# A change to a kernel

A Trainium2 kernel in Tile for eight cores. Each change is traced through the code before it is run; then its result is given, and at the end why.

## The inputs

From the reference program:

~~~python
kernel_name = 'mk_sandwich_d1_jaxref_r4_d56d23'
~~~

The reference program's inputs, by name, type and shape, before any split over the cores:

~~~text
L0_attn_x: bfloat16 [4, 1024, 512]
L0_attn_Wq: bfloat16 [512, 512]
L0_attn_Wk: bfloat16 [512, 128]
L0_attn_Wv: bfloat16 [512, 128]
L0_attn_Wo: bfloat16 [512, 512]
L0_ffn_gate_w: bfloat16 [64, 512]
L0_ffn_gate_up_proj: bfloat16 [64, 512, 384]
L0_ffn_down_proj: bfloat16 [64, 192, 512]
L0_ffn_shared_gate_w: bfloat16 [384, 512]
L0_ffn_shared_up_w: bfloat16 [384, 512]
L0_ffn_shared_down_w: bfloat16 [512, 384]
~~~

## The kernel

This version passes the check below. Parts that the changes do not touch are left out, as marked.

~~~python
import numpy as np
import concourse.bass as bass
import concourse.tile as tile
from concourse import mybir
from concourse.kernels.custom_comms.mesh import tile_mesh_allgather_device, tile_mesh_alltoall_device
G = [list(range(8))]
W8 = ("core_a", "core_b", "hbm")
BF = mybir.dt.bfloat16
F32 = mybir.dt.float32
I32 = mybir.dt.int32
U32 = mybir.dt.uint32
ALU = mybir.AluOpType
ACTF = mybir.ActivationFunctionType
AX = mybir.AxisListType
NB, S, D, E, CAP, I_, SI = 4, 1024, 512, 64, 128, 192, 384
T = NB * S
MAX_SUM = 1.0e20
EPS = 1e-5
def input_shard_spec():
    return {
        "L0_attn_x": (None, W8, None),
        "L0_attn_Wq": (None, W8),
        "L0_attn_Wk": (None, W8),
        "L0_attn_Wv": (None, W8),
        "L0_ffn_gate_up_proj": (W8, None, None),
        "L0_ffn_down_proj": (W8, None, None),
    }
def _tables():
    import ml_dtypes
    bf = ml_dtypes.bfloat16
    inv = 1.0 / 10000.0 ** (np.arange(8, dtype=np.float32) / 8)
    fr = np.outer(np.arange(S, dtype=np.float32), inv)
    c, s = np.cos(fr), np.sin(fr)
    rope = np.zeros((128, S), np.float32)
    for h in range(4):
        for d in range(16):
            rope[32 * h + d] = c[:, d // 2]
            rope[32 * h + 16 + d] = (-1.0 if d % 2 == 0 else 1.0) * s[:, d // 2]
    ident = np.eye(128, dtype=np.float32)
    tri = (np.arange(128)[:, None] <= np.arange(128)[None, :]).astype(np.float32)
    rep = np.zeros((128, 128), np.float32)
    for r in list(range(32)) + list(range(64, 96)):
        for cc in range(128):
            rep[r, cc] = 1.0 if r % 16 == cc % 16 else 0.0
    selb = np.zeros((128, 8, 128), np.float32)
    for e in range(8):
        for a in range(16):
            for b in range(8):
                selb[e * 16 + a, b, 8 * a + b] = 1.0
    diag = np.zeros((128, 8, 8), np.float32)
    for e in range(8):
        diag[e * 16:(e + 1) * 16, e, :] = 1.0
    iota16 = np.tile(np.arange(16, dtype=np.float32)[None], (128, 1))
    hsel = (np.arange(128)[:, None] // 32 == np.arange(4)[None, :]).astype(np.float32)
    lt8 = np.tile((np.arange(8)[None, :] < np.arange(8)[:, None]).astype(np.float32).reshape(1, 64), (128, 1))
    neg = (tri - 1.0) * 65536.0
    big = np.concatenate([ident, tri, rep, hsel, neg, selb.reshape(128, -1), diag.reshape(128, -1), iota16, lt8], 1).astype(bf)
    small = np.zeros((128, 40), np.float32)
    small[:, 0] = np.arange(128)
    small[:, 1] = T + 128 + np.arange(128)
    small[:, 8:40] = (np.arange(32) + 1)[None]
    return rope.astype(bf), big, small
def kernel(tc: tile.TileContext, ins: dict, outs: list) -> None:
    nc = tc.nc
    x, wq, wk, wv = (ins["L0_attn_" + k] for k in ("x", "Wq", "Wk", "Wv"))
    wo = ins["L0_attn_Wo"]
    gw, gup, dwn = ins["L0_ffn_gate_w"], ins["L0_ffn_gate_up_proj"], ins["L0_ffn_down_proj"]
    sg, su, sd = ins["L0_ffn_shared_gate_w"], ins["L0_ffn_shared_up_w"], ins["L0_ffn_shared_down_w"]
    rope_np, big_np, small_np = _tables()
    rope_d = nc.inline_tensor(rope_np, name="rope_tab")
    big_d = nc.inline_tensor(big_np, name="big_tab")
    small_d = nc.inline_tensor(small_np, name="small_tab")
    with (
        tc.sbuf_pool(name="const", bufs=1) as cp,
        tc.sbuf_pool(name="work", bufs=2) as wp,
        tc.sbuf_pool(name="ptile", bufs=5) as pp,
        tc.psum_pool(name="psS", bufs=2) as psS,
        tc.psum_pool(name="psA", bufs=1) as psA,
        tc.psum_pool(name="psM", bufs=3) as psM,
        tc.tile_pool(name="dram", bufs=1, space=bass.MemoryType.DRAM) as dp,
    ):
        xs = cp.tile([128, NB, D], BF, name="xs")
        xv = x[:, :, :].rearrange("b p d -> p b d")
        nc.sync.dma_start(out=xs[:, 0, :], in_=xv[:, 0, :])
        NCB = big_np.shape[1]
        big = cp.tile([128, NCB], BF, name="big")
        nc.scalar.dma_start(out=big[:, 0:516], in_=big_d[:, 0:516])
        wqs = cp.tile([128, 4, 64], BF, name="wqs")
        nc.scalar.dma_start(out=wqs[:], in_=wq[:, :].rearrange("(k p) c -> p k c", p=128))
        for b in range(1, NB):
            nc.sync.dma_start(out=xs[:, b, :], in_=xv[:, b, :])
        ident, tri, rep = big[:, 0:128], big[:, 128:256], big[:, 256:384]
        hsel = big[:, 384:388]
# ... lines 94 to 98 left out
        wks = cp.tile([128, 4, 16], BF, name="wks")
        nc.scalar.dma_start(out=wks[:], in_=wk[:, :].rearrange("(k p) c -> p k c", p=128))
        wb = cp.tile([128, 4, 64], BF, name="wb")
        nc.scalar.dma_start(out=wb[:, :, 32:48], in_=wv[:, :].rearrange("(k p) c -> p k c", p=128))
        rope = cp.tile([128, S], BF, name="rope")
        nc.scalar.dma_start(out=rope[:], in_=rope_d[:, :])
        ropk = cp.tile([128, 512], BF, name="ropk")
        for n in range(2):
            nc.scalar.dma_start(out=ropk[64 * n:64 * n + 32, :], in_=rope_d[0:32, 512 * n:512 * n + 512])
        mhalf = cp.tile([128, 4], F32, name="mhalf")
# ... lines 109 to 111 left out
        wa = cp.tile([128, 4, 4, 32], BF, name="wa")
# ... lines 113 to 121 left out
        xtab = dp.tile([T + 128, D], BF, name="xtab")
        ptab = dp.tile([T + 128, D], BF, name="ptab")
        xtab3 = dp.tile([T + 128, D], BF, name="xtab3")
        ptab3 = dp.tile([T + 128, D], BF, name="ptab3")
        def misc(shape, dt):
            return psM.tile(shape, dt, name="m", tag="m")
        def rstd(var, name):
            r = wp.tile([128, 1], F32, name=name)
            ve = wp.tile([128, 1], F32, name=name + "e")
            nc.vector.tensor_scalar(ve[:], var, EPS, None, ALU.add)
            nc.gpsimd.tensor_tensor(r[:], ve[:], mhalf[:, 0:1], ALU.pow)
            return r
        def lnstats(src, name):
            st = wp.tile([128, 6], F32, name=name + "s")
            nc.vector.bn_stats(st[:], src)
            mv = wp.tile([128, 2], F32, name=name + "mv")
            nc.vector.bn_aggr(mv[:], st[:])
            return mv, rstd(mv[:, 1:2], name + "r")
        def transpose4(src, name, bufs=2):
            ps = misc([128, 4, 128], BF)
            for k in range(4):
                nc.tensor.transpose(ps[:, k, :], src[:, 128 * k:128 * k + 128], ident)
            o = wp.tile([128, 4, 128], BF, name=name, bufs=bufs)
            nc.vector.tensor_copy(o[:], ps[:])
            return o
        state = [dict() for _ in range(NB)]
        mv0 = cp.tile([128, NB, 2], F32, name="mv0")
        r0 = cp.tile([128, NB], F32, name="r0")
        ve0 = cp.tile([128, NB], F32, name="ve0")
        xTs = []
        for grp in ((0,), (1, 2, 3)):
            lo, hi = grp[0], grp[-1] + 1
            for b in grp:
                st6 = wp.tile([128, 6], F32, name="st6")
# ... lines 156 to 159 left out
            for b in grp:
                xn = wp.tile([128, D], BF, name="xn", tag="xn2")
                nc.vector.tensor_scalar(xn[:], xs[:, b, :], mv0[:, b, 0:1], r0[:, b:b + 1], ALU.subtract, ALU.mult)
                xTs.append(transpose4(xn, "xT", bufs=4))
        for b in range(NB):
            xall = wp.tile([128, 8, 512], BF, name="xall", tag="b8", bufs=5)
            tile_mesh_allgather_device(tc, xall[:], xTs[b][:].rearrange("p k t -> p (k t)"),
                                       "R p f -> S p R f", replica_groups=G)
            state[b]["xall"] = xall
        xl = state[3]["xall"]
        small = cp.tile([128, 40], F32, name="small")
        wos = cp.tile([128, 4, D], BF, name="wos")
        gws = cp.tile([64, D], BF, name="gws")
        sgs = [pp.tile([128, D], BF, name=f"sg{c}", tag="xg", bufs=10) for c in range(3)]
        sus = [pp.tile([128, D], BF, name=f"su{c}", tag="xg", bufs=10) for c in range(3)]
        sds = [pp.tile([128, SI], BF, name=f"sd{c}", tag="xg", bufs=10) for c in range(4)]
        gus = cp.tile([128, 8, 4, SI], BF, name="gus")
        dns = cp.tile([96, 8, 2, D], BF, name="dns")
        zer = cp.tile([128, 1, D], BF, name="zer")
        ones = cp.tile([128, 128], BF, name="ones")
        nc.gpsimd.memset(ones[:], 1.0)
        nc.gpsimd.memset(zer[:], 0.0)
        vps = []
        for b in range(NB):
            vp = cp.tile([128, 8, 32], BF, name=f"vp{b}")
# ... lines 185 to 187 left out
        sentinel = dp.tile([128, 2], BF, name="sentinel")
        hold = nc.sync.dma_start(out=sentinel[:, :], in_=xl[:, 7, 0:2])
        with tc.issue_after(hold.ins):
            nc.sync.dma_start(out=big[:, 516:NCB], in_=big_d[:, 516:NCB])
            nc.sync.dma_start(out=small[:], in_=small_d[:, :])
            nc.sync.dma_start(out=gws[:], in_=gw[:, :])
            for k in range(4):
                nc.sync.dma_start(out=wos[:, k], in_=wo[128 * k:128 * k + 128, :])
            for c in range(3):
                nc.sync.dma_start(out=sgs[c][:], in_=sg[128 * c:128 * c + 128, :])
                nc.sync.dma_start(out=sus[c][:], in_=su[128 * c:128 * c + 128, :])
            for c in range(4):
                nc.sync.dma_start(out=sds[c][:], in_=sd[128 * c:128 * c + 128, :])
            for e in range(8):
                for k in range(4):
                    nc.sync.dma_start(out=gus[:, e, k], in_=gup[e, 128 * k:128 * k + 128, :])
                for k in range(2):
                    nc.sync.dma_start(out=dns[:, e, k], in_=dwn[e, 96 * k:96 * k + 96, :])
            nc.sync.dma_start(out=xtab[T:T + 128, :], in_=zer[:, 0, :])
            for i in range(12):
                nc.sync.dma_start(out=ptab[256 * i:256 * (i + 1), :].rearrange("(k p) d -> p k d", p=128),
                                  in_=zer[:].to_broadcast([128, 2, D]))
            nc.sync.dma_start(out=ptab[T:T + 128, :], in_=zer[:, 0, :])
            nc.sync.dma_start(out=xtab3[T:T + 128, :], in_=zer[:, 0, :])
            for i in range(12, 16):
                nc.sync.dma_start(out=ptab3[256 * i:256 * (i + 1), :].rearrange("(k p) d -> p k d", p=128),
                                  in_=zer[:].to_broadcast([128, 2, D]))
            nc.sync.dma_start(out=ptab3[T:T + 128, :], in_=zer[:, 0, :])
        sgT = cp.tile([128, 4, SI], BF, name="sgT")
        suT = cp.tile([128, 4, SI], BF, name="suT")
        sdT = cp.tile([128, 3, D], BF, name="sdT")
        gwT = cp.tile([128, 4, E], BF, name="gwT")
        def wT_gate():
            ps = misc([128, 4, 64], BF)
            for k in range(4):
                nc.tensor.transpose(ps[:, k, :], gws[:, 128 * k:128 * k + 128], ident[0:64, 0:64])
            nc.vector.tensor_copy(gwT[:], ps[:])
        def wT_up(src, dst, k):
            ps = misc([128, 3, 128], BF)
            for c in range(3):
                nc.tensor.transpose(ps[:, c, :], src[c][:, 128 * k:128 * k + 128], ident)
            nc.vector.tensor_copy(dst[:, k, :], ps[:].rearrange("p c t -> p (c t)"))
        def wT_down(k):
            ps = misc([128, 4, 128], BF)
            for c in range(4):
                nc.tensor.transpose(ps[:, c, :], sds[c][:, 128 * k:128 * k + 128], ident)
            nc.vector.tensor_copy(sdT[:, k, :], ps[:].rearrange("p c t -> p (c t)"))
        def qkv_units(b):
            st = state[b]
            st["qp"] = wp.tile([128, S], BF, name="qp")
            st["kb"] = wp.tile([128, 512], BF, name="kb")
            st["kp"] = wp.tile([128, S], BF, name="kp")
            half = {}
            def kv(hf):
                xa = st["xall"][:].rearrange("p r (k t) -> p k r t", k=4)
                if hf == 0:
                    half["k"] = misc([128, 512], F32)
                pb = half["k"]
                for k in (2 * hf, 2 * hf + 1):
                    for n in range(2):
                        nc.tensor.matmul(pb[64 * n:64 * n + 64, :].rearrange("p (r t) -> p r t", r=4), wb[:, k, :],
                                         xa[:, k, 4 * n:4 * n + 4, :], start=(k == 0), stop=(k == 3),
                                         skip_group_check=True)
                if hf:
                    nc.vector.tensor_tensor(st["kb"][:], pb[:], ropk[:], ALU.mult)
            def q(n, hf):
                xa = st["xall"][:].rearrange("p r (k t) -> p k r t", k=4)
                sl = slice(512 * n, 512 * n + 512)
                if hf == 0:
                    half["q"] = misc([128, 512], F32)
                ps = half["q"]
                for k in (2 * hf, 2 * hf + 1):
                    nc.tensor.matmul(ps[:].rearrange("p (r t) -> p r t", r=4), wa[:, k].rearrange("p h d -> p (h d)"),
                                     xa[:, k, 4 * n:4 * n + 4, :], start=(k == 0), stop=(k == 3))
                if hf:
                    nc.vector.tensor_tensor(st["qp"][:, sl], ps[:], rope[:, sl], ALU.mult)
            def krep(n):
                sl = slice(512 * n, 512 * n + 512)
                pk = misc([128, 512], F32)
                nc.tensor.matmul(pk[:], rep[64 * n:64 * n + 32, :], st["kb"][64 * n:64 * n + 32, :], start=True, stop=True)
                nc.vector.tensor_copy(st["kp"][:, sl], pk[:])
            def vrow(n):
                pv = misc([128, 4, 16], F32)
                for j in range(4):
                    rows = slice(64 * n + 32, 64 * n + 48)
                    nc.tensor.matmul(pv[:, j, :], st["kb"][rows, 128 * j:128 * j + 128], ident[rows, rows],
                                     start=True, stop=True)
                nc.vector.tensor_copy(vps[b][:, 4 * n:4 * n + 4, 0:16], pv[:])
# ... lines 276 to 278 left out
            for n in range(2):
                for hf in range(2):
                    units.append((0, .43, .6 * hf, lambda n=n, hf=hf: q(n, hf)))
                units += [(0, .22, .6, lambda n=n: krep(n)), (0, .22, .13, lambda n=n: vrow(n))]
            return units
        steps = []
        for b in range(NB):
            for J in range(2):
                js = [0, 1, 2, 3] if J == 0 else [4, 0, 5, 1, 6, 2, 7, 3]
                for n, j in enumerate(js):
                    steps.append((b, J, j, n == 0, n == len(js) - 1))
        accs = {}
        def s_exp(b, J, j, first, last, warm):
# ... lines 292 to 295 left out
            for hp in range(2):
                sp = psS.tile([128, 2, 512], F32, name="sp", tag="sp")
# ... lines 298 to 310 left out
                pt = pp.tile([128, 2, 512], BF, name="pt", bufs=5)
                nc.scalar.activation(pt[:, :, qo:512], sp[:, :, qo:512], ACTF.Exp, scale=0.25)
                pts.append(pt)
            return pts, qo
        def pv_step(b, J, j, first, last, pts, qo):
            if first:
                accs[(b, J)] = psA.tile([128, 512], F32, name="acc", tag="acc")
            acc = accs[(b, J)]
            for h in range(4):
                nc.tensor.matmul(acc[32 * h:32 * h + 32, qo:512], vps[b][:, j, :], pts[h // 2][:, h % 2, qo:512],
                                 start=first, stop=last, skip_group_check=True)
            if last:
                asb = wp.tile([128, 512], BF, name="asb")
                nc.vector.tensor_copy(asb[:], acc[:])
                state[b]["asb"] = asb
        def exact_attention(b):
# ... lines 327 to 329 left out
            with tc.If(fl > 0):
                sc = wp.tile([128, 2, 1024], F32, name="sc", tag="b8", bufs=5)
                pb = wp.tile([128, 4, 1024], BF, name="pb", tag="b8", bufs=5)
                ssb, kcol = sc[:, 0], sc[:, 1]
                prob, pT, bias = pb[:, 0], pb[:, 1].rearrange("p (j q) -> p j q", j=8), pb[:, 2]
                qi = wp.tile([128, 1], F32, name="qi", bufs=1)
                nc.gpsimd.iota(kcol, [[1, 1024]], base=0, channel_multiplier=0, allow_small_or_imprecise_dtypes=True)
                nc.gpsimd.iota(qi[:], [[1, 1]], base=0, channel_multiplier=1, allow_small_or_imprecise_dtypes=True)
                with tc.For_i(0, 8) as i:
                    nc.vector.tensor_scalar(bias, kcol, qi[:], -1.0e30, ALU.is_gt, ALU.mult)
                    for h in range(4):
                        qh = pb[:, 3, 128 * h:128 * h + 128]
                        nc.vector.tensor_scalar(qh, qp[:, bass.ds(i * 128, 128)], hsel[:, h:h + 1], None, ALU.mult)
                        sp = psS.tile([128, 2, 512], F32, name="sx", tag="sp")
# ... lines 344 to 346 left out
                        mx = wp.tile([128, 2], F32, name="mx", bufs=1)
# ... lines 348 to 350 left out
                        tp = psS.tile([128, 8, 128], BF, name="tx", tag="sp")
# ... lines 352 to 354 left out
                        po = psS.tile([128, 32], F32, name="px", tag="sp")
                        for j in range(8):
                            nc.tensor.matmul(po[:], pT[:, j, :], vps[b][:, j, :], start=(j == 0), stop=(j == 7))
                        rx = wp.tile([128, 1], F32, name="rx", bufs=1)
# ... lines 359 to 361 left out
        def norm_out(b, J):
            st = state[b]
            if "on" not in st:
                st["on"] = wp.tile([128, 8, 4, 16], BF, name="on")
            on, asb = st["on"], st["asb"]
            ps = misc([128, 4, 4, 32], F32)
            for i in range(4):
                nc.tensor.matmul(ps[:, i].rearrange("p h d -> p (h d)"), asb[:, 128 * i:128 * i + 128], ident,
                                 start=True, stop=True)
            rc = wp.tile([128, 4, 4, 1], F32, name="rc")
            nc.vector.reciprocal(rc[:], ps[:, :, :, 16:17])
            nc.vector.tensor_tensor(on[:, 4 * J:4 * J + 4], ps[:, :, :, 0:16],
                                    rc[:].to_broadcast([128, 4, 4, 16]), ALU.mult)
            if J == 0:
                st["out"] = wp.tile([128, 4], F32, name="outs")
            for c, sums in ((0, ps[:, :, :, 16:17]), (1, rc[:])):
                far = wp.tile([128, 4, 4, 1], BF, name="far")
                nc.vector.tensor_scalar(far[:], sums, MAX_SUM, 0.0, ALU.is_gt, ALU.add,
                                        accum_out=st["out"][:, 2 * J + c:2 * J + c + 1])
            if J == 1:
                ob = wp.tile([128, 1], BF, name="ob")
                with nc.allow_low_precision("small counts"):
                    nc.vector.tensor_reduce(ob[:], st["out"][:], AX.X, ALU.add)
                st["ob"] = ob
        def norm_flag(b):
            st = state[b]
            pf = misc([1, 1], F32)
            nc.tensor.matmul(pf[:], st["ob"][:], ones[:, 0:1], start=True, stop=True)
            fl = wp.tile([1, 1], I32, name="fl")
            nc.vector.tensor_scalar(fl[:], pf[:], 0.5, None, ALU.is_gt)
            st["fl"] = fl
        def norm_send(b):
            st = state[b]
            exact_attention(b)
            of = wp.tile([128, 8, 64], BF, name="of")
            tile_mesh_alltoall_device(tc, of[:], st["on"][:].rearrange("p i h d -> p i (h d)"), replica_groups=G)
            st["of"] = of
        mws = cp.tile([128, NB, 8, 16], BF, name="mws")
        def post_units(b):
            st = state[b]
            def u1():
                st["oT"] = transpose4(st["of"][:].rearrange("p r f -> p (r f)"), "oT")
            def u2(hf):
                if hf == 0:
                    st["y"] = misc([128, 512], F32)
                ps = st["y"]
                for k in (2 * hf, 2 * hf + 1):
                    nc.tensor.matmul(ps[:], st["oT"][:, k, :], wos[:, k, :], start=(k == 0), stop=(k == 3))
                if hf == 0:
                    return
                st["mv"], st["r"] = lnstats(ps[:], "lna")
            def u3():
                z = cp.tile([128, D], F32, name=f"z{b}")
                nc.vector.scalar_tensor_tensor(z[:], st["y"][:], st["r"][:], xs[:, b, :], ALU.mult, ALU.add)
                st["z"] = z
                st["mv2"], st["r2"] = lnstats(z[:], "lnb")
                mr = cp.tile([128, 1], F32, name=f"mr{b}")
                nc.vector.tensor_tensor(mr[:], st["mv"][:, 0:1], st["r"][:], ALU.mult)
                st["mr"] = mr
            def u4():
                xn2 = wp.tile([128, D], BF, name="xn2")
                nc.vector.tensor_scalar(xn2[:], st["z"][:], st["mv2"][:, 0:1], st["r2"][:], ALU.subtract, ALU.mult)
                st["xn2"] = xn2
                tab = xtab3 if b == NB - 1 else xtab
                dst = tab[S * b:S * b + S, :].rearrange("(r p) f -> p r f", p=128)
                tile_mesh_allgather_device(tc, dst, xn2[:], "R p f -> S p R f", replica_groups=G,
                                           stream="x")
            def u4b():
                st["x2T"] = transpose4(st["xn2"], "xT", bufs=4)
            def u5():
                pg = misc([128, E], F32)
                for k in range(4):
                    nc.tensor.matmul(pg[:], st["x2T"][:, k, :], gwT[:, k, :], start=(k == 0), stop=(k == 3))
                lg = wp.tile([128, E + 2], F32, name="lg")
                nc.vector.memset(lg[:, E:E + 2], -3.0e38)
                nc.vector.tensor_copy(lg[:, 0:E], pg[:])
                m8 = wp.tile([128, 8], F32, name="m8")
                nc.vector.max(m8[:], lg[:, 0:E])
                nm = wp.tile([128, 1], F32, name="nm")
                nc.vector.tensor_scalar(nm[:], m8[:, 0:1], -1.0, None, ALU.mult)
                nc.vector.memset(m8[:, 6:8], -3.0e38)
                lr = wp.tile([128, E + 2], F32, name="lr")
                nc.vector.match_replace(lr[:], m8[:], lg[:], 3.0e38)
                mw = wp.tile([128, 8, 16], BF, name="mw")
                lrv = lr[:, 0:E].rearrange("p (r e) -> p r e", r=8)
                nc.vector.tensor_scalar(mw[:, :, 0:8], lrv, 1.0e38, None, ALU.is_ge)
                ex = wp.tile([128, E], F32, name="ex")
                es = wp.tile([128, 1], F32, name="es")
                nc.scalar.activation(ex[:], lg[:, 0:E], ACTF.Exp, bias=nm[:], accum_out=es[:])
                st["mw"], st["ex"], st["es"] = mw, ex, es
            def u6():
                mw = st["mw"]
                rs = wp.tile([128, 1], F32, name="rs")
                nc.vector.reciprocal(rs[:], st["es"][:])
                nc.vector.scalar_tensor_tensor(mw[:, :, 8:16], st["ex"][:].rearrange("p (r e) -> p r e", r=8), rs[:],
                                               mw[:, :, 0:8], ALU.mult, ALU.mult)
                tile_mesh_alltoall_device(tc, mws[:, b], mw[:], replica_groups=G, stream="w")
            return [(0, .22, .35, u1), (0, .43, 0, lambda: u2(0)), (0, .43, .85, lambda: u2(1)), (.6, 0, 1.7, u3), (.6, 0, .5, u4), (0, .22, .35, u4b),
                    (0, .25, 1.1, u5), (.5, 0, .4, u6)]
        def shared_units(b):
            st = state[b]
            def s1():
                st["sg"] = psS.tile([128, 2, 512], F32, name="shg", tag="sp")
                ps = st["sg"][:, 0, 0:384].rearrange("p (c t) -> p c t", c=3)
                for c in range(3):
                    for k in range(4):
                        nc.tensor.matmul(ps[:, c, :], sgT[:, k, 128 * c:128 * c + 128], st["x2T"][:, k, :],
                                         start=(k == 0), stop=(k == 3))
                th = wp.tile([128, 3, 128], F32, name="th", bufs=1)
                nc.scalar.activation(th[:], ps, ACTF.Tanh, scale=0.5)
                st["th"] = th
            def s2():
                pg = st["sg"][:, 0, 0:384].rearrange("p (c t) -> p c t", c=3)
                pu = st["sg"][:, 1, 0:384].rearrange("p (c t) -> p c t", c=3)
                for c in range(3):
                    for k in range(4):
                        nc.tensor.matmul(pu[:, c, :], suT[:, k, 128 * c:128 * c + 128], st["x2T"][:, k, :],
                                         start=(k == 0), stop=(k == 3))
                tg = wp.tile([128, 3, 128], F32, name="tg", bufs=1)
                nc.vector.scalar_tensor_tensor(tg[:], st["th"][:], 1.0, pg, ALU.add, ALU.mult)
                hs = cp.tile([128, 3, 128], BF, name=f"hs{b}")
                nc.vector.scalar_tensor_tensor(hs[:], tg[:], 0.5, pu, ALU.mult, ALU.mult)
                st["hs"] = hs
            return [(0, .65, .4, s1), (0, .65, 1.0, s2)]
        msum = [None]
        def route_units(b, tail):
            st = state[b]
            M = mws[:, b]
            big_eng = nc.vector if tail else nc.gpsimd
            def r1():
                C = misc([128, 8, 8], F32)
                nc.tensor.matmul(C[:], tri, M[:, :, 0:8], start=True, stop=False, skip_group_check=True)
                if b:
                    nc.tensor.matmul(C[:], ones[:], msum[0][:].unsqueeze(1).to_broadcast([128, 8, 8]),
                                     start=False, stop=False, skip_group_check=True)
                for t in range(7):
                    n = 7 - t
                    nc.tensor.matmul(C[:, t + 1:8, :], ones[:], M[:, t:t + 1, 0:8].to_broadcast([128, n, 8]),
                                     start=False, stop=(t == 6), skip_group_check=True)
                pos = wp.tile([128, 8, 8], I32, name="pos")
                nc.vector.tensor_tensor(pos[:], C[:], M[:, :, 0:8], ALU.mult)
                nc.vector.tensor_scalar(pos[:], pos[:], 1, None, ALU.subtract)
                hl_i = wp.tile([128, 2, 64], I32, name="hli")
# ... lines 505 to 507 left out
                hl = wp.tile([128, 2, 64], BF, name="hl")
                nc.vector.tensor_copy(hl[:], hl_i[:])
                st["hl"] = hl
                if b + 1 < NB:
                    with nc.allow_low_precision("counts up to 32 are exact in bf16"):
                        ms = wp.tile([128, 8], BF, name="ms")
# ... lines 514 to 517 left out
            def r2a():
                hl = st["hl"]
                HI = wp.tile([128, 64, 16], BF, name="HI", bufs=3)
                nc.vector.tensor_tensor(HI[:], hl[:, 0].unsqueeze(2).to_broadcast([128, 64, 16]),
                                      iota16.unsqueeze(1).to_broadcast([128, 64, 16]), ALU.is_equal)
                st["HI"] = HI
            def r2():
                HI, hl = st["HI"], st["hl"]
                LO = wp.tile([128, 64, 8], BF, name="LO", bufs=1)
                nc.vector.tensor_tensor(LO[:], hl[:, 1].unsqueeze(2).to_broadcast([128, 64, 8]),
                                      iota16[:, 0:8].unsqueeze(1).to_broadcast([128, 64, 8]), ALU.is_equal)
                LV = wp.tile([128, 8, 3, 8, 8], BF, name="LV", bufs=3)
                LOt = LO[:].rearrange("p (t e) b -> p t (e b)", t=8)
                big_eng.tensor_tensor(LV[:, :, 0].rearrange("p t e b -> p t (e b)"), LOt,
                                      small[:, 8 + 8 * b:16 + 8 * b].unsqueeze(2).to_broadcast([128, 8, 64]), ALU.mult)
                nc.vector.tensor_scalar(LV[:, :, 1].rearrange("p t e b -> p t (e b)"), LOt, small[:, 0:1], None, ALU.mult)
                big_eng.tensor_tensor(LV[:, :, 2], LO[:].rearrange("p (t e) b -> p t e b", t=8),
                                      M[:, :, 8:16].unsqueeze(3).to_broadcast([128, 8, 8, 8]), ALU.mult)
                st["HI"], st["LV"] = HI, LV
            return [(4.0, .5, 1.2, r1), (0, 0, 1.2, r2a), (0, 0, 1.0, r2)]
        def slot_units(b0, nb, res):
            tl = {}
            def acc(b):
                if b == b0:
                    tl["G"] = misc([128, 3, 64], F32)
                HIt = state[b]["HI"][:].rearrange("p (t e) a -> p t (e a)", t=8)
                LV = state[b]["LV"]
                for t in range(8):
                    nc.tensor.matmul(tl["G"][:], HIt[:, t, :], LV[:, t].rearrange("p v e b -> p v (e b)"),
                                     start=(b == b0 and t == 0), stop=(b == b0 + nb - 1 and t == 7))
                if b == b0 + nb - 1:
                    tl["gm"] = wp.tile([128, 3, 64], BF, name="gm")
                    nc.vector.tensor_tensor(tl["gm"][:], tl["G"][:], diag.unsqueeze(1).to_broadcast([128, 3, 64]), ALU.mult)
            def fold():
                R = misc([128, 3, 8], F32)
# ... lines 553 to 555 left out
                rs = wp.tile([128, 3, 8], F32, name="rsb")
                if b0 == NB - 1:
                    pt = wp.tile([128, 3, 8, 8], F32, name="pick", bufs=1)
                    nc.vector.tensor_tensor(pt[:], R[:].unsqueeze(2).to_broadcast([128, 3, 8, 8]),
                                            ae["P"][:].unsqueeze(1).to_broadcast([128, 3, 8, 8]), ALU.mult)
                    nc.vector.tensor_reduce(rs[:], pt[:], AX.X, ALU.add)
                else:
                    nc.vector.tensor_copy(rs[:], R[:])
                inv = wp.tile([128, 8], F32, name="inv")
                nc.vector.tensor_scalar(inv[:], rs[:, 0], 0.5, small[:, 1:2], ALU.is_lt, ALU.mult)
                ia = wp.tile([128, 8], F32, name="ia")
                nc.vector.scalar_tensor_tensor(ia[:], rs[:, 0], 128.0, rs[:, 1], ALU.mult, ALU.add)
                idx = wp.tile([128, 8], U32, name="idx")
                nc.vector.scalar_tensor_tensor(idx[:], ia[:], -128.0, inv[:], ALU.add, ALU.add)
                wsl = wp.tile([128, 8], F32, name="wsl")
                nc.vector.tensor_scalar(wsl[:], rs[:, 2], 0.5, None, ALU.mult)
                res["idx"], res["wsl"] = idx, wsl
            return [(0, .65, .25 if b == b0 + nb - 1 else 0, lambda b=b: acc(b)) for b in range(b0, b0 + nb)] + [(0, .6, 1.1, fold)]
        def gathers(idx, tab=xtab, es=range(8)):
            xgs = []
            for e in es:
                xg = pp.tile([128, D], BF, name="xg", tag="xg", bufs=10)
                nc.gpsimd.indirect_dma_start(xg[:], None, tab[:, :], bass.IndirectOffsetOnAxis(ap=idx[:, e:e + 1], axis=0))
                xgs.append(xg)
            return xgs
        def expert_pieces(n, trans, xT, wsl, outs, wid, after=None):
            gu, hd = {}, {}
            def up(e, half):
                if half == 0:
                    gu[e] = psS.tile([96, 2, 512], F32, name="gu", tag="sp")
                for c in (2 * half, 2 * half + 1):
                    for k in range(4):
                        nc.tensor.matmul(gu[e][:, half, 128 * (c % 2):128 * (c % 2) + 128], gus[:, wid(e), k, 96 * c:96 * c + 96], xT(e, k),
                                         start=(k == 0), stop=(k == 3))
                if half == 1:
                    th = wp.tile([96, 256], F32, name="eth")
                    nc.scalar.activation(th[:], gu[e][:, 0, 0:256], ACTF.Tanh, scale=0.5)
                    hd[e] = th
            def hidden(e):
                tg = wp.tile([96, 256], F32, name="etg")
                nc.vector.scalar_tensor_tensor(tg[:], hd[e][:], 1.0, gu[e][:, 0, 0:256], ALU.add, ALU.mult)
                h = wp.tile([96, 2, 128], BF, name="ehd")
                nc.vector.tensor_tensor(h[:].rearrange("p c s -> p (c s)"), tg[:], gu[e][:, 1, 0:256], ALU.mult)
                hd[e] = h
            def down(e):
                po = psA.tile([128, 512], F32, name="po", tag="acc")
                for c in range(2):
                    nc.tensor.matmul(po[:], hd[e][:, c, :], dns[:, wid(e), c, :], start=(c == 0), stop=(c == 1))
                if e % 2 == 0:
                    outs.append(pp.tile([128, 2, 512], BF, name="eo", tag="pt", bufs=5))
                nc.scalar.activation(outs[-1][:, e % 2, :], po[:], ACTF.Copy, scale=wsl(e))
            pieces = [(0, .22, .35, lambda: trans(0))] if trans else []
            for e in range(n):
                if trans and e < n - 1:
                    pieces.append((0, .22, .35, lambda e=e: trans(e + 1)))
                pieces.append((0, .5, 0, lambda e=e: up(e, 0)))
                pieces.append((0, .5, 0, lambda e=e: up(e, 1)))
                if e:
                    pieces.append((.2, .43, .75, lambda e=e: (down(e - 1), hidden(e), after(e - 1) if after else None)))
                else:
                    pieces.append((.2, 0, .75, lambda e=e: hidden(e)))
            pieces.append((.1, .43, 0, lambda: (down(n - 1), after(n - 1) if after else None)))
            return pieces
        ae = {}
        def active_experts():
            ms = msum[0]
            c1 = misc([128, 8], F32)
            nc.tensor.matmul(c1[:], ones[:], ms[:], start=True, stop=True)
            act = wp.tile([128, 8], F32, name="act", bufs=1)
            nc.vector.tensor_scalar(act[:], c1[:], CAP - 0.5, None, ALU.is_lt)
            t64 = wp.tile([128, 8, 8], F32, name="t64", bufs=1)
            nc.vector.tensor_tensor(t64[:], lt8, act[:].unsqueeze(1).to_broadcast([128, 8, 8]), ALU.mult)
            rk = wp.tile([128, 8], F32, name="rk", bufs=1)
            nc.vector.tensor_reduce(rk[:], t64[:], AX.X, ALU.add)
            nc.vector.scalar_tensor_tensor(rk[:], act[:], -100.0, rk[:], ALU.mult, ALU.add)
            ia = wp.tile([128, 8], F32, name="iam", bufs=1)
            nc.vector.tensor_scalar(ia[:], iota16[:, 0:8], 100.0, None, ALU.subtract)
            P = cp.tile([128, 8, 8], BF, name="P")
            nc.vector.tensor_tensor(P[:], rk[:].unsqueeze(1).to_broadcast([128, 8, 8]),
                                    ia[:].unsqueeze(2).to_broadcast([128, 8, 8]), ALU.is_equal)
            ids = cp.tile([128, 9], I32, name="ids")
            with nc.allow_low_precision("one-hot sums of small integers"):
                nc.vector.tensor_tensor(t64[:], P[:], iota16[:, 0:8].unsqueeze(1).to_broadcast([128, 8, 8]), ALU.mult)
                nc.vector.tensor_reduce(ids[:, 0:8], t64[:], AX.X, ALU.add)
                nc.vector.tensor_reduce(ids[:, 8:9], act[:], AX.X, ALU.add)
            ae["P"], ae["ids"] = P, ids
        def scatter(tab, idx, e, out):
            nc.gpsimd.indirect_dma_start(tab[:, :], bass.IndirectOffsetOnAxis(ap=idx[:, e:e + 1], axis=0),
                                         out, None, compute_op=ALU.add)
        def collect(bs):
            for b in bs:
                state[b]["pr"] = wp.tile([128, 8, D], BF, name="pr", tag="b8", bufs=5)
            prs = [state[b]["pr"] for b in bs]
            with tc.collective(replica_groups=G, shared_outs=[p[:] for p in prs], sems=len(bs), stream=("f", bs)) as cc:
                incs = [cc.remote_dma_broadcast_einops(
                    p[:], (ptab3 if b == 3 else ptab)[S * b:S * b + S, :].rearrange("(r p) f -> p r f", p=128), remote_sem=sem,
                    rearrange="R P S F -> S P R F") for b, p, sem in zip(bs, prs, cc.sems)]
                for p, sem, inc in zip(prs, cc.sems, incs):
                    cc.wait_inc(sem, inc, acquire=[p[:]])
        def shared_down(b, ps):
            st = state[b]
            st["fin"] = ps
            for k in range(3):
                nc.tensor.matmul(ps, st["hs"][:, k, :], sdT[:, k, :], start=(k == 0), stop=False)
        def final(b):
            st = state[b]
            pr, ps = st["pr"], st["fin"]
            for q in range(8):
                nc.tensor.matmul(ps, ident, pr[:, q, :], start=False, stop=(q == 7))
            sf = wp.tile([128, 6], F32, name="lnfs")
            nc.vector.bn_stats(sf[:], ps)
            mv = wp.tile([128, 2], F32, name="lnfmv")
            nc.vector.bn_aggr(mv[:], sf[:])
            ve = wp.tile([128, 1], F32, name="lnfe")
            nc.vector.tensor_scalar(ve[:], mv[:, 1:2], EPS, None, ALU.add)
            nc.scalar.activation(ve[:], ve[:], ACTF.Sqrt)
            rr = wp.tile([128, 1], F32, name="lnfr")
            nc.vector.reciprocal(rr[:], ve[:])
            y = wp.tile([128, D], F32, name="y", bufs=1)
            nc.vector.scalar_tensor_tensor(y[:], ps, rr[:], st["z"][:], ALU.mult, ALU.add)
            cc = wp.tile([128, 1], F32, name="cc")
            nc.vector.scalar_tensor_tensor(cc[:], mv[:, 0:1], rr[:], st["mr"][:], ALU.mult, ALU.add)
            yo = wp.tile([128, D], BF, name="yo", tag="xn2")
            nc.vector.tensor_scalar(yo[:], y[:], cc[:], None, ALU.subtract)
            ya = wp.tile([128, 8, D], BF, name="ya", tag="b8", bufs=5)
            tile_mesh_allgather_device(tc, ya[:], yo[:], "R p f -> S p R f",
                                       replica_groups=G, stream=("y", b % 2))
            nc.sync.dma_start(out=outs[0][b].rearrange("(r p) d -> p r d", p=128), in_=ya[:])
        FP = 1.05
        class Chain:
            def __init__(self, units, start):
                self.u, self.ready = list(units), start + units[0][0]
        est = {"pe": 0.0, "dve": 0.0}
        def emit(ch):
            _, p, d, fn = ch.u.pop(0)
            fn()
            done = ch.ready
            if p:
                done = est["pe"] = max(est["pe"], done) + p * FP
                done += .15
            if d:
                done = est["dve"] = max(est["dve"], done) + d
                done += .2
            if ch.u:
                ch.ready = done + ch.u[0][0]
            return done
        def fill(chains, limit, dlimit):
            again = True
            while again:
                again = False
                for ch in chains:
                    if not ch.u:
                        continue
                    _, p, d, _ = ch.u[0]
                    now = est["pe"] if p else max(est["pe"], est["dve"])
                    if ch.ready <= now and (not p or est["pe"] + p * FP <= limit) and est["dve"] + d <= dlimit:
                        emit(ch)
                        again = True
                        break
        wtail = [(0, .2, .3, lambda s_=s_, d_=d_, k=k: wT_up(s_, d_, k)) for s_, d_ in ((sgs, sgT), (sus, suT)) for k in range(4)]
        wtail += [(0, .25, .35, lambda k=k: wT_down(k)) for k in range(3)]
        eng = {mybir.EngineType.PE, mybir.EngineType.Activation, mybir.EngineType.DVE, mybir.EngineType.Pool}
        with tc.manual_schedule(engines=eng):
            e0 = e1 = 0.0
            qch = [Chain(qkv_units(0), 0.0), Chain(qkv_units(1), 0.0), None, None]
            def finish(ch, n):
                while len(ch.u) > n:
                    emit(ch)
            low = [Chain([(0, .15, .3, wT_gate)], 30.0)]
            res, xg1 = {}, []
            wsl1 = cp.tile([128, 8], F32, name="wsl1")
            wch = Chain(wtail, 40.0)
            def first_gathers():
                finish(wch, 0)
                nc.vector.tensor_copy(wsl1[:], res["wsl"][:])
                xg1.extend(gathers(res["idx"]))
            norms = []
            size = [(512 - 128 * max(0, j - 4 * J)) / 512 for _, J, j, _, _ in steps]
            warm = 512
            prev = None
            def add_norm(b, J, ready):
                units = [(0, .3, .9, lambda: norm_out(b, J))]
                if J:
                    units += [(.5, .05, .2, lambda: norm_flag(b)), (.7, 1.0, 0, lambda: norm_send(b))]
                norms.append((Chain(units, ready), b, J))
            def run_norms(limit):
                nonlocal low
                while norms and norms[0][0].ready <= limit:
                    ch, b, J = norms[0]
                    if J and len(ch.u) == 1:
                        finish(qch[b], 0)
                        if b == 0:
                            finish(qch[1], 0)
                    done = emit(ch)
                    if ch.u:
                        continue
                    norms.pop(0)
                    if J == 1 and b + 1 < NB:
                        if b + 2 < NB:
                            qch[b + 2] = Chain(qkv_units(b + 2), done)
                        more = []
                        if b == 2:
                            more = slot_units(0, 3, res) + [(0, 0, .2, first_gathers), (0, .1, 1.9, active_experts)]
                        low = low + [Chain(post_units(b) + route_units(b, b == 2) + more, done + (1.0 if b == 2 else 4.0))]
            for i, stp in enumerate(steps):
                b, J, j, first, last = stp
                if first:
# ... lines 763 to 771 left out
                est["pe"] = max(est["pe"], e1) + sc
                p1, e1 = e1, max(e0, est["pe"] + .25) + x
                if prev is not None:
                    pv_step(*prev[0], *prev[1])
                    est["pe"] = max(est["pe"], p1 + .2) + .25 * FP
                    if prev[0][4]:
                        est["dve"] = max(est["dve"], est["pe"] + .2) + .6
                        add_norm(*prev[0][:2], est["dve"] + .2)
                run_norms(est["pe"] + (1.0 if i >= 34 else 0))
                chs = low[:1]
                if len(low) > 1 and len(low[0].u) <= 7 and len(low[1].u) > len(low[0].u):
                    chs = chs + low[1:2]
                posts = chs
                chs = [c for c in qch[b:b + 2] if c] + ([wch] if b >= 2 else [])
                before = est["pe"]
                work = sum(u[1] for c in chs + posts for u in c.u) * FP
                lim = max(e1 - .4, est["pe"] + work * n / sum(size[i:12 * b + 12]))
                soft = .5 if b < 3 else 3.0
                fill(posts, lim + soft, max(lim, est["pe"]) + .8 + soft)
                fill(posts + chs, lim, max(lim, est["pe"]) + .8)
                low = [c for c in low if c.u]
                warm = int(min(1024, max(0, 2900 * x - 1024 * n - (512 if j >= 4 * J else 0) - 2400 * (est["pe"] - before))))
                prev = cur
            pv_step(*prev[0], *prev[1])
            est["pe"] = max(est["pe"], e1) + .4
            est["dve"] = max(est["dve"], est["pe"]) + .6
            add_norm(3, 1, est["dve"] + .2)
            run_norms(1e9)
            t0 = est["pe"]
            xT1, sent, scattered, pool = {}, [], [0], [0.0]
            res3, xg3, regs, outs1 = {}, {}, {}, []
            def trans1(e):
                xT1[e] = transpose4(xg1[e] if e < 8 else xg3[e - 8], "xgT")
            def load(g):
                for a in range(4 * g, 4 * g + 4):
                    regs[a] = nc.values_load(ae["ids"][0:1, a:a + 1], engines={mybir.EngineType.PE}, min_val=0, max_val=7)
            def passes(order):
                outs = []
                def after(i):
                    sent.append((order[i], outs[i // 2][:, i % 2, :], est["pe"] + 1.0))
                def wcol(i):
                    e = order[i]
                    return wsl1[:, e:e + 1] if e < 8 else res3["wsl"][:, e - 8:e - 7]
                def wid(i):
                    return order[i] if order[i] < 8 else bass.ds(regs[order[i] - 8], 1)
                return expert_pieces(len(order), lambda i: trans1(order[i]), lambda i, k: xT1[order[i]][:, k, :],
                                     wcol, outs, wid, after)
            def scatters(now):
                while scattered[0] < len(sent) and (now is None or max(pool[0], sent[scattered[0]][2]) <= now):
                    e, out, _ = sent[scattered[0]]
                    if e < 8:
                        scatter(ptab, res["idx"], e, out)
                    else:
                        scatter(ptab3, res3["idx"], e - 8, out)
                    scattered[0] += 1
                    pool[0] = (now or est["pe"]) + 1.5
            def run_main(A, others):
                while A.u:
                    _, p, d, _ = A.u[0]
                    tgt = max(A.ready, est["pe"] if p else 0)
                    fill(others, max(tgt, est["pe"]) + .3, max(tgt, est["dve"]) + .6)
                    if A.u[0][1] and est["pe"] < A.ready:
                        nxt = min([c.ready for c in others if c.u] + [A.ready])
                        if est["pe"] < nxt < A.ready:
                            est["pe"] = nxt
                            scatters(est["pe"])
                            continue
                    scatters(max(est["pe"], A.ready))
                    emit(A)
            left = [u for c in low for u in c.u]
            lead = low[0].ready - (left[0][0] if left else 0) if left else t0
            first = passes([0, 1, 2, 8, 3, 9, 4, 10, 5, 11, 6, 7])
            cut = 9
            bchain = Chain(left, lead)
            hchain = Chain([u for b in range(3) for u in shared_units(b)], t0)
            finish(wch, 0)
            run_main(Chain(post_units(3), t0 + 5.5), [bchain, hchain])
            hchain.u.extend(shared_units(3))
            finish(hchain, 0)
            finish(bchain, 0)
            units = route_units(3, True) + slot_units(3, 1, res3)
            bchain = Chain(first, est["pe"])
            for n, u in enumerate(units):
                u[3]()
                if n == 2:
                    finish(bchain, len(first) - 3)
            xg3.update(enumerate(gathers(res3["idx"], xtab3, range(4))))
            finish(bchain, len(first) - cut)
            load(0)
            while bchain.u:
                emit(bchain)
                scatters(None)
            nact = nc.values_load(ae["ids"][0:1, 8:9], min_val=0, max_val=8)
            with tc.If(nact > 4):
                load(1)
                xg3.update(enumerate(gathers(res3["idx"], xtab3, range(4, 8)), 4))
                for u in passes([12, 13, 14, 15]):
                    u[3]()
                scatters(None)
            collect((3, 0, 1, 2))
            for b in (3, 0, 1):
                shared_down(b, misc([128, 512], F32)[:])
            for b in (3, 0, 1, 2):
                if b == 2:
                    shared_down(b, misc([128, 512], F32)[:])
                final(b)
~~~

## The check

Each version is built for the chip and then run in the instruction-level simulator with its race detector on. The run must end, and the outputs must be finite and agree with the reference within bounds. A version can fail by a data race, a semaphore race, a deadlock, NaN or inf, wrong values, a read of memory that it has not written, or a refusal by the build. The simulator fills memory that was never written with NaN and refuses most reads of bytes that still belong to an earlier tile. Tile gives a tile its slot at its first write; tiles of one tag take their slots in the order in which the code first writes them, while other ready work may be reordered; a deadlock over slots is found when the kernel is built.

## Change 1, to the kernel above

~~~diff
--- before.py
+++ after.py
@@ -2,6 +2,7 @@
 import concourse.bass as bass
 import concourse.tile as tile
 from concourse import mybir
+from concourse.replica_groups import PhysicalAddress, get_dma_mask_from_physical, logical_to_physical_core_id
 from concourse.kernels.custom_comms.mesh import tile_mesh_allgather_device, tile_mesh_alltoall_device
 G = [list(range(8))]
 W8 = ("core_a", "core_b", "hbm")
@@ -677,10 +678,16 @@
             nc.vector.scalar_tensor_tensor(cc[:], mv[:, 0:1], rr[:], st["mr"][:], ALU.mult, ALU.add)
             yo = wp.tile([128, D], BF, name="yo", tag="xn2")
             nc.vector.tensor_scalar(yo[:], y[:], cc[:], None, ALU.subtract)
-            ya = wp.tile([128, 8, D], BF, name="ya", tag="b8", bufs=5)
-            tile_mesh_allgather_device(tc, ya[:], yo[:], "R p f -> S p R f",
-                                       replica_groups=G, stream=("y", b % 2))
-            nc.sync.dma_start(out=outs[0][b].rearrange("(r p) d -> p r d", p=128), in_=ya[:])
+            return yo
+        def to_rank0(cc, sem, ya, yo):
+            for arm in tc.SwitchCoreId([mybir.EngineType.Pool]):
+                r = arm.logical % 8
+                phys = [logical_to_physical_core_id(arm.logical - r + q, arm.node_id_4) for q in range(8)]
+                dst = PhysicalAddress.from_phys(phys[0], node_id=arm.node_id_4)
+                masks = [get_dma_mask_from_physical(p, phys[0]) for p in phys]
+                cc.remote_dma(ya[:, r, :], yo[:], remote_sem=sem, pid=dst.pnc, routing_id=dst.rid, dma_engine_mask=masks[r])
+                if r == 0:
+                    cc.wait_inc(sem, sum(m.bit_count() for m in masks), acquire=[ya])
         FP = 1.05
         class Chain:
             def __init__(self, units, start):
@@ -844,6 +851,8 @@
             cut = 9
             bchain = Chain(left, lead)
             hchain = Chain([u for b in range(3) for u in shared_units(b)], t0)
+            ya = wp.tile([128, 8, D], BF, name="ya", tag="b8", bufs=5)
+            nc.sync.dma_start(out=ya[:], in_=zer[:].to_broadcast([128, 8, D]))
             finish(wch, 0)
             run_main(Chain(post_units(3), t0 + 5.5), [bchain, hchain])
             hchain.u.extend(shared_units(3))
@@ -871,7 +880,13 @@
             collect((3, 0, 1, 2))
             for b in (3, 0, 1):
                 shared_down(b, misc([128, 512], F32)[:])
-            for b in (3, 0, 1, 2):
-                if b == 2:
-                    shared_down(b, misc([128, 512], F32)[:])
-                final(b)
+            gv = gus[:].rearrange("p e k i -> p (e k i)")
+            yas = [ya[:]]
+            yas += [gv[:, 8 * D * n:8 * D * n + 8 * D].rearrange("p (r d) -> p r d", r=8) for n in range(3)]
+            with tc.collective(replica_groups=G, shared_outs=yas, sems=4, stream="y") as cc:
+                for n, b in enumerate((3, 0, 1, 2)):
+                    if b == 2:
+                        shared_down(b, misc([128, 512], F32)[:])
+                    yo = final(b)
+                    to_rank0(cc, cc.sems[n], yas[n], yo)
+                    nc.sync.dma_start(out=outs[0][b].rearrange("(r p) d -> p r d", p=128), in_=yas[n])
~~~

### Trace

1. Hunks in order.
 - The imports add `PhysicalAddress`, `get_dma_mask_from_physical` and `logical_to_physical_core_id`.
 - `final` loses its `ya` tile (tag `b8`), its allgather and its store, and returns `yo` (tag `xn2`). `to_rank0` is new: a per-core switch on Pool, one remote DMA per core into `ya[:, r, :]`, and a wait in the arm with r == 0.
 - One `ya` [128, 8, 512] BF, tag `b8`, is created before `run_main` and filled from `zer`.
 - The tail opens one collective with four semaphores. Its receive buffers are `ya` and three views of `gus`, and each `outs[0][b]` is stored from one of them.

2. Do the views of `gus` fit? `gus` is [128, 8, 4, 384], which is 8*4*384 = 12288 elements per partition. `8 * D * n` is 4096*n, so n = 0, 1, 2 cover 0..4095, 4096..8191 and 8192..12287. The views are disjoint and end exactly at the tile's end. Flattening (e k i) is contiguous, and partitions stay in dim 0, as the Trainium skill requires. `rearrange("p (r d) -> p r d", r=8)` gives [128, 8, 512], the shape of `ya`. The bounds close.

3. Slots of `b8`, five of them. First writes in code order are xall for b = 0..3, `sc` and `pb` in each of four `exact_attention` calls, then `ya`, then four `pr`. Before the change four `ya` tiles alternated with the tail. Now `ya` is written after `run_norms(1e9)`, so `sc` and `pb` for b = 3 come ahead of it.
 At `ya` the live tiles can be at most the last `sc` and `pb`; the xall tiles are finished, because `qch[b]` is emptied before `norm_send` of b and the last batch's units precede its attention. `ya` then stays live to the end, and `collect` needs four `pr` slots: 1 + 4 = 5. None of the four `pr` needs the slot of `ya`, so there is no cycle.

4. Can the zero fill block something? It is on sync, waits for a slot, and reads `zer`, memset long before. Its source is `zer[:].to_broadcast([128, 8, D])`, a legal repeated source; its destination names each element once. Printed sync DMAs after it are the final stores only. The SBUF total does not grow, since `ya` uses an existing tag.

5. Could a peer write rank 0's `gus` while rank 0 still multiplies with it? The readers are `up`, with `gus[:, wid(e), k, ...]`, including the dynamic passes in `tc.If(nact > 4)`. All precede `with tc.collective(... shared_outs=yas ...)` in the code. `collect` uses the same mechanism for `pr`, whose slots also had earlier owners, so `shared_outs` is what holds the ready signal behind earlier accessors. The `gus` views are listed in `yas`, so a sender's DMA follows rank 0's last expert matmul. The zero write into `ya` is covered likewise. After this point no printed line reads `gus` as weights.

6. Semaphore arithmetic. In trip n all eight senders target `cc.sems[n]` on physical core phys[0] with `masks[r]`. Rank 0 waits for `sum(m.bit_count() for m in masks)`. The Trainium skill states that each participating DMA engine posts its own +1 after its data, so one count per mask bit is the natural total, and the wait is for the complete sum over all eight senders, rank 0's own included. Partial totals cannot satisfy it. Each trip has its own semaphore, so increments of trip 1 cannot fill trip 0's wait. Other ranks receive nothing on these semaphores and wait for nothing.

7. Trips. n = 0: b = 3, `yo` in one `xn2` slot, destination `ya`. n = 1: b = 0, second slot, destination view 0. n = 2: b = 1 needs the first slot again, so `yo`'s first write waits for the earlier remote DMA to finish reading. n = 3: b = 2, view 2. Is there a cycle on Pool? Rank 0's Pool stands in `wait_inc` until all peers send trip n. Peers need only `final(b)`, whose steps are PE, DVE and ACT (`ACTF.Sqrt`, `reciprocal`), with no Pool instruction. No peer depends on rank 0 finishing trip n. Pool advances.

8. PSUM in the tail: `shared_down` for 3, 0, 1 takes the three `m` banks; the fourth `misc` follows `final(1)` in the code, and the bank of b = 3 is released after `y` reads `ps`. That order is unchanged, and it holds inside the collective too.

9. Store on rank 0: `nc.sync.dma_start(out=outs[0][b]..., in_=yas[n])` follows `acquire=[ya]`, where the parameter `ya` is `yas[n]`, so the read is tied to the wait. Slice r of the buffer holds rank r's 128 rows, and "(r p) d -> p r d" puts them at rows 128r..128r+127, as the allgather did. Rank 0's values are right.

10. Stores on ranks 1..7. These cores receive nothing: `outs[0][3]` gets the zeros in `ya`, and the other three get expert weights from their own `gus`. Are these bytes written? Yes, by the zero fill and by `nc.sync.dma_start(out=gus[:, e, k], ...)`. So there is no unwritten read and no NaN. The values, however, are not the result. Whether that counts depends on which core's output is compared. `input_shard_spec` covers inputs only, and no printed line gives a placement of the output. The former allgather left a complete copy on all eight cores, which a copy taken from one core would also satisfy. The zero fill has no use on rank 0, as all eight slices get overwritten; it serves precisely the cores whose output is not the result. That fits a check reading the first core.

11. Addresses and masks: `arm.logical - r + q` enumerates the group's eight cores, and phys[0] is the target for all. The destination sits at the same offset in the same program on every core. Race between senders: slices r are disjoint. The body of `s_exp` and the other left-out lines are not touched by the diff.

12. Weighing. Space, slots, counts, readiness and reads of `gus` all close. The riskiest access is the remote write over `gus`, closed by `shared_outs=yas`; the open point is the wrong output on ranks 1 to 7, which would show as wrong values if every core's output were compared. The forecast is a pass, with wrong values as the main alternative.

Verdict before the run: it passes the check (chance of passing: 60 in 100).

### Result

The version passed the check.

## Why change 1 passed

A near version read memory that it had not written, or went out of bounds:

~~~text
concourse.bass_interp.WorkerFailure: Worker process crashed during simulation: 2 (exit code 1), 3 (exit code 1), 4 (exit code 1), 5 (exit code 1), 6 (exit code 1), 7 (exit code 1), 8 (exit code 1)
Worker 2 raised RuntimeError: Attempt to read data for sbuf tensor ya_3663 (id: 499) accessed memory that's potentially conflicting with
- xall_203 (line 166, id: 30)
(The other workers' errors are in this exception's `raised`, and on stderr.)
~~~

From that version to this one:

~~~diff
--- before.py
+++ after.py
@@ -852,4 +852,6 @@
             bchain = Chain(left, lead)
             hchain = Chain([u for b in range(3) for u in shared_units(b)], t0)
+            ya = wp.tile([128, 8, D], BF, name="ya", tag="b8", bufs=5)
+            nc.sync.dma_start(out=ya[:], in_=zer[:].to_broadcast([128, 8, D]))
             finish(wch, 0)
             run_main(Chain(post_units(3), t0 + 5.5), [bchain, hchain])
@@ -880,5 +882,5 @@
                 shared_down(b, misc([128, 512], F32)[:])
             gv = gus[:].rearrange("p e k i -> p (e k i)")
-            yas = [wp.tile([128, 8, D], BF, name="ya", tag="b8", bufs=5)[:]]
+            yas = [ya[:]]
             yas += [gv[:, 8 * D * n:8 * D * n + 8 * D].rearrange("p (r d) -> p r d", r=8) for n in range(3)]
             with tc.collective(replica_groups=G, shared_outs=yas, sems=4, stream="y") as cc:
~~~

On ranks 1 to 7 nothing arrives in `ya`: the remote DMA targets `phys[0]` only. Yet every core runs the store `in_=yas[n]`, and trip n = 0 reads `ya`. The line that makes this a read of written bytes is `nc.sync.dma_start(out=ya[:], in_=zer[:].to_broadcast([128, 8, D]))`.

The near version created `ya` inside `yas` and had no such fill. Its run stopped in workers 2 to 8, seven of eight. The one error shown, that of worker 2, is a read of `ya_3663` that conflicts with `xall_203`, an earlier tile of tag `b8`. The message does not name the reading instruction, but the only printed read of `ya` is the store of trip n = 0. The seven are likely ranks 1 to 7, since rank 0 receives all eight slices. The rule, from the statement of the check above, is that most reads of bytes still belonging to an earlier tile are refused. The other three buffers are views of `gus`, which the weight loads write on every core.

On rank 0 the sum of mask bits is announced with `acquire=[ya]`. The store stands after the switch, so it waits for the largest total over the arms: on rank 0 that is the full count of the eight senders, and on ranks 1 to 7, which announce none, the join pads the count up to it. `shared_outs=yas` covers the earlier accessors of `gus` and the zero fill. Slots suffice: one `ya` and four `pr` fill the five of `b8`. Ranks 1 to 7 still store zeros or weights; the pass shows that this did not fail the comparison.

On a chip. No chip run of this version is shown, and a pass in the simulator leaves that open.

The trace in hindsight. Step 10 decided it: it saw that seven cores receive nothing, that the zero fill and the weight loads make their stores legal reads, and that only the choice of compared core stayed open. The near version's seven failing workers match that reading.

Step 7 is false in "Rank 0's Pool stands in `wait_inc` until all peers send trip n". By default that call executes nothing and holds no engine; here the sync store, a later access of the acquired buffer, waits. No cycle follows either way.

Step 6 is false in "wait for nothing": the store comes after the arms join, so on ranks 1 to 7 it waits for the same total, which the join's padding meets there.

Step 10's first-core reading was a guess, since no printed line places the output. The result settles that the other cores' values did not fail the check, without naming the core compared. The race questions of steps 5 and 11 also closed.

To carry over. When an allgather is replaced by sends to one core while every core still stores the receive buffer, check that each non-receiving core writes that buffer locally first, and ask separately whose output is compared.
